# A change to a kernel

A Trainium2 kernel in Tile. Each change is traced through the code before it is run; then its result is given, and at the end why.

## The inputs

The reference program's inputs, by name, type and shape:

~~~text
x: float32 [4, 512, 512]
ctx_2048: float32 [4, 1024, 512]
mask_BxS2_bk0: bool [4, 1024]
g_xattn: float32 [2]
g_ffn: float32 [2]
L0_ffn_router_w: float32 [8, 512]
L0_ffn_wg: float32 [8, 512, 512]
L0_ffn_wu: float32 [8, 512, 512]
L0_ffn_wd: float32 [8, 512, 512]
L1_xattn_Wq: float32 [512, 512]
L1_xattn_bq: float32 [512]
L1_xattn_Wk: float32 [512, 512]
L1_xattn_bk: float32 [512]
L1_xattn_Wv: float32 [512, 512]
L1_xattn_bv: float32 [512]
L1_xattn_Wo: float32 [512, 512]
L1_xattn_bo: float32 [512]
L1_ffn_w1: float32 [8, 512, 2048]
L1_ffn_b1: float32 [8, 2048]
L1_ffn_w2: float32 [8, 2048, 512]
L1_ffn_b2: float32 [8, 512]
~~~

## The kernel

This version passes the check below. Parts that the changes do not touch are left out, as marked.

~~~python
from contextlib import ExitStack
import concourse.bass as bass
import concourse.tile as tile
from concourse import mybir
from concourse.masks import make_identity
from concourse._compat import with_exitstack
FP = mybir.dt.float32
BF = mybir.dt.bfloat16
F8 = mybir.dt.float8e4
U8 = mybir.dt.uint8
U32 = mybir.dt.uint32
AF = mybir.ActivationFunctionType
ALU = mybir.AluOpType
AX = mybir.AxisListType
PSUM = bass.MemoryType.PSUM
P = 128
MAGIC = 12582912.0
NEG = -1.0e30
LN_EPS = 1e-5
# ... lines 20 to 47 left out
):
    nc = tc.nc
    B, S, D = x.shape
    M = mem.shape[1]
    E = wgT.shape[0]
    F = w1.shape[2]
    NT = S // P
    NK = D // P
    NM = M // P
    NF = F // P
    NH = 16
    HD = D // NH
    CAP = S // E
    HALF = 512
    def pool(stack, name, bufs=1, side=None, space=None):
        kw = {"name": name, "bufs": bufs}
        if side is not None:
            kw["side"] = side
        if space is not None:
# ... lines 67 to 72 left out
    ident_bf = const.tile([P, P], BF, tag="ident_bf", name="ident_bf")
# ... lines 74 to 81 left out
    xs = []
    for b in range(B):
        xt = xpool.tile([P, NT, D], FP, tag=f"x{b}", name=f"x{b}")
        xs.append(xt)
    gates = const.tile([P, 4], FP, tag="gates", name="gates")
    graw = const.tile([P, 4], FP, tag="graw", name="graw")
    nc.gpsimd.dma_start(out=graw[:, 0:2], in_=g_xattn.to_broadcast([P, 2]))
    nc.gpsimd.dma_start(out=graw[:, 2:4], in_=g_ffn.to_broadcast([P, 2]))
    gate_x0, gate_x1 = gates[:, 0:1], gates[:, 1:2]
    gate_f0, gate_f1 = gates[:, 2:3], gates[:, 3:4]
# ... lines 92 to 104 left out
    nc.gpsimd.memset(eps_c, LN_EPS)
    stat = pool(ctx, "stat", bufs=3)
    mv_of = {}
    def ln_part(b, j, tag):
        if j == 0:
            mv_of[b] = stat.tile([P, NT, 2], FP, tag="mv", name=f"mv_{tag}_{b}", bufs=6)
        bn = stat.tile([P, 6], FP, tag="bn", name=f"bn_{tag}_{b}_{j}")
        nc.vector.bn_stats(bn, xs[b][:, j, :])
        nc.vector.bn_aggr(mv_of[b][:, j, :], bn)
    def tables(var, w, tag):
        lv = stat.tile([P, w], FP, tag=f"lv{w}", name=f"lv_{tag}")
        nc.scalar.activation(lv, var, AF.Ln, bias=eps_c)
        r0 = stat.tile([P, w], FP, tag=f"r0{w}", name=f"r0_{tag}", bufs=4)
        nc.scalar.activation(r0, lv, AF.Exp, scale=-0.5)
        return r0
    def newton(var, r0, w, tag, eng):
        ve = stat.tile([P, w], FP, tag=f"ve{w}", name=f"ve_{tag}")
        eng.tensor_scalar(ve, var, LN_EPS, None, ALU.add)
        q1 = stat.tile([P, w], FP, tag=f"q1{w}", name=f"q1_{tag}")
        q2 = stat.tile([P, w], FP, tag=f"q2{w}", name=f"q2_{tag}")
        rstd = stat.tile([P, w], FP, tag=f"rstd{w}", name=f"rstd_{tag}", bufs=6)
        if w == 1:
            eng.tensor_scalar(q1, r0, r0, ve, ALU.mult, ALU.mult)
        else:
            q0 = stat.tile([P, w], FP, tag=f"q0{w}", name=f"q0_{tag}")
# ... lines 130 to 132 left out
        eng.tensor_tensor(rstd, q2, r0, ALU.mult)
        return rstd
    def rsqrt(var, w, tag, eng):
        return newton(var, tables(var, w, tag), w, tag, eng)
    def ln_stats(b, tag, eng):
        mv = mv_of.pop(b)
        return mv[:, :, 0], rsqrt(mv[:, :, 1], NT, f"{tag}_{b}", eng)
    def normalise(dst, b, j, mean, rstd):
        nc.vector.tensor_scalar(
            dst, xs[b][:, j, :], mean, rstd, ALU.subtract, ALU.mult
        )
    def evacuate(i, dst, src):
        if i % 2:
            nc.vector.tensor_copy(dst, src)
        else:
            nc.scalar.copy(dst, src)
    ET = mybir.EngineType
    NQ = B * NT
    NS = NQ + E - 1
# ... lines 152 to 158 left out
    y_d = tc.dram_tile([NS * P, D], FP, name="y_d")
    wmean = sortp.tile([P, 3, E], FP, tag="wmean", name="wmean")
    oh_all = sortp.tile([P, NQ, E], BF, tag="oh_all", name="oh_all")
    rank_all = sortp.tile([P, NQ], FP, tag="rank_all", name="rank_all")
    ws_all = sortp.tile([P, 2, NS], FP, tag="ws_all", name="ws_all")
    widx = sortp.tile([P, NS], U32, tag="widx", name="widx")
    ridx = sortp.tile([P, NS], U32, tag="ridx", name="ridx")
    pos = const.tile([P, NQ], U32, tag="pos", name="pos")
    earlier = sortp.tile([P, P], BF, tag="earlier", name="earlier")
# ... lines 168 to 172 left out
    ones_b = sortp.tile([P, P], BF, tag="ones_b", name="ones_b")
# ... lines 174 to 183 left out
    first = sortp.tile([P, NS], FP, tag="first", name="first")
    nc.gpsimd.iota(
        first, pattern=[[P, NS]], base=0, channel_multiplier=0,
        allow_small_or_imprecise_dtypes=True,
    )
    first_lane = sortp.tile([P, NS], FP, tag="first_lane", name="first_lane")
    nc.gpsimd.iota(
        first_lane, pattern=[[P, NS]], base=0, channel_multiplier=1,
        allow_small_or_imprecise_dtypes=True,
    )
    upto = sortp.tile([P, E, E], FP, tag="upto", name="upto")
    nc.gpsimd.memset(upto, 0.0)
# ... lines 196 to 202 stand in the diff
    def fetch_row(back, b, j):
        t = ((b - 1) % B) * NT + j
        nc.gpsimd.indirect_dma_start(
            out=back, out_offset=None, in_=y_d[:, :],
            in_offset=bass.IndirectOffsetOnAxis(ap=pos[:, t : t + 1], axis=0),
        )
        back_of[b, j] = back
    def add_row(b, j, eng):
        xt = xs[b][:, j, :]
        eng.tensor_tensor(xt, xt, back_of.pop((b, j)), ALU.add)
    row_stats = {}
    def row_0(j):
        add_row(0, j, nc.vector)
        bn = stat.tile([P, 6], FP, tag="bn", name=f"bn_r_{j}")
        nc.vector.bn_stats(bn, xs[0][:, j, :])
        mv = stat.tile([P, 2], FP, tag="mv1", name=f"mv_r_{j}", bufs=4)
        nc.vector.bn_aggr(mv, bn)
        row_stats[j] = mv, tables(mv[:, 1:2], 1, f"r_{j}")
    late_stack = ctx.enter_context(ExitStack())
    memc = pool(late_stack, "memc")
# ... lines 223 to 226 left out
    def ln_tile(n, tag):
        b, j = place_of(n)
        bn = sst.tile([P, 6], FP, tag="bn", name=f"bn_{tag}_{n}")
        nc.vector.bn_stats(bn, xs[b][:, j, :])
        mv = sst.tile([P, 2], FP, tag="mv1", name=f"mv_{tag}_{n}")
        nc.vector.bn_aggr(mv, bn)
        ve = sst.tile([P, 1], FP, tag="ve1", name=f"ve_{tag}_{n}")
        nc.vector.tensor_scalar(ve, mv[:, 1:2], LN_EPS, None, ALU.add)
        lv = sst.tile([P, 1], FP, tag="lv1", name=f"lv_{tag}_{n}")
        nc.scalar.activation(lv, mv[:, 1:2], AF.Ln, bias=eps_t)
        r0 = sst.tile([P, 1], FP, tag="r01", name=f"r0_{tag}_{n}")
        nc.scalar.activation(r0, lv, AF.Exp, scale=-0.5)
        q0 = sst.tile([P, 1], FP, tag="q01", name=f"q0_{tag}_{n}")
        nc.vector.tensor_scalar(q0, r0, r0, ve, ALU.mult, ALU.mult)
        q1 = sst.tile([P, 1], FP, tag="q11", name=f"q1_{tag}_{n}")
        nc.vector.tensor_scalar(q1, q0, -0.5, 1.5, ALU.mult, ALU.add)
        rstd = sst.tile([P, 1], FP, tag=f"rs1{tag}", name=f"rstd_{tag}_{n}", bufs=4)
        nc.vector.tensor_scalar(rstd, q1, r0, None, ALU.mult)
        return mv, rstd
    def normalise_tile(dst, n, mv, rstd):
        b, j = place_of(n)
        nc.vector.tensor_scalar(
            dst, xs[b][:, j, :], mv[:, 0:1], rstd, ALU.subtract, ALU.mult
        )
    with ExitStack() as st:
        rawp = pool(st, "raw")
        wk = pool(st, "a_work", bufs=2)
        ps_s = pool(st, "a_ps_s", bufs=1, space=PSUM)
        ps_p = pool(st, "a_ps_p", bufs=2, space=PSUM)
        ps_1 = pool(st, "a_ps_1", bufs=1, space=PSUM)
# ... lines 257 to 260 left out
        mem_of, raw_of, asum_of, xn_of, xnT_of, pr_of, prT_of, s_of = (
# ... lines 262 to 265 left out
        def load_x(p):
            b = place_of(p * NT)[0]
            nc.sync.dma_start(out=xs[b], in_=x[b].rearrange("(t p) d -> p t d", p=P))
        def load_memT(p):
# ... lines 270 to 274 left out
            mk8 = wk.tile([P, M], U8, tag="mk8", name=f"mk8_{b}", bufs=1)
            nc.sync.dma_start(out=mk8, in_=mask[b : b + 1, :].to_broadcast([P, M]))
            mem_of[p] = [t, None, mk8, None, None]
        def load_first():
# ... lines 279 to 282 left out
            mk8 = wk.tile([P, M], U8, tag="mk8", name=f"mk8_{b}", bufs=1)
            nc.scalar.dma_start(out=mk8, in_=mask[b : b + 1, :].to_broadcast([P, M]))
            t = memp.tile([P, NK, M], FP, tag="memT", name=f"memT_{b}", bufs=1)
            m = memp.tile([P, NM, D], FP, tag="mem", name=f"mem_{b}")
            nc.sync.dma_start(out=xs[b][:, 0, :], in_=x_0[:, 0, :])
            for h in range(M // HALF):
# ... lines 289 to 293 left out
                nc.sync.dma_start(
                    out=xs[b][:, 1 + 2 * h : min(3 + 2 * h, NT), :],
# ... lines 296 to 305 left out
        def set_mask(p):
            mk8 = mem_of[p][2]
            bias = wk.tile([P, M], FP, tag="mbias", name=f"mbias_{p}")
            if p == 0:
                nc.vector.tensor_scalar(bias, mk8, -1.0, -NEG / scale0, ALU.add, ALU.mult)
            else:
                nc.scalar.activation(
                    bias, mk8, AF.Copy, scale=-NEG / scale0, bias=NEG / scale0
                )
            mem_of[p][3] = bias
        def set_valid(p):
            valid = sst.tile([P, 1], FP, tag="valid", name=f"valid_{p}")
            gv = sst.tile([P, 1], FP, tag="gv", name=f"gv_{p}")
            if p == 0:
                nc.vector.tensor_reduce(valid, mem_of[p][2], AX.X, ALU.max)
            else:
                junk = rawp.tile([P, NK * D], BF, tag="junk", name=f"junk_mk_{p}", bufs=1)
                nc.scalar.activation(junk[:, 0:M], mem_of[p][2], AF.Abs, accum_out=valid)
            nc.vector.tensor_scalar(gv, valid, 1.0, gate_x0, ALU.min, ALU.mult)
            mem_of[p][4] = gv
# ... lines 326 to 339 left out
        def weight_sum(q):
            asum = sst.tile([P, 1], FP, tag="asum", name=f"asum_{q}")
            junk = rawp.tile([P, NK * D], BF, tag="junk", name=f"junk_{q}", bufs=1)
            nc.scalar.activation(junk, raw_of[q], AF.Abs, accum_out=asum)
            asum_of[q] = asum
        def weight_scale(q):
            e, k = divmod(q, 3)
            tot = ps_1.tile([P, 512], FP, tag="tot", name=f"tot_{q}")
            nc.tensor.matmul(
                tot[:, 0:1], lhsT=ones, rhs=asum_of.pop(q), start=True, stop=True
            )
            m = wmean[:, k, e : e + 1]
            nc.vector.tensor_scalar(
                m, tot[:, 0:1], 1.0 / (D * D), Q_EPS, ALU.mult, ALU.max
# ... lines 354 to 359 left out
        def weight_store(q):
            e, k = divmod(q, 3)
            t = rawp.tile([P, NK * D], F8, tag="tern", name=f"t_{q}", bufs=3)
            nc.scalar.activation(t, raw_of.pop(q), AF.Copy, bias=-MAGIC, saturate=False)
# ... lines 364 to 366 left out
        def prepare(n):
            mv, rstd = ln_tile(n, "a")
            xn = wk.tile([P, D], FP, tag="xn", name=f"a_xn_{n}")
            normalise_tile(xn, n, mv, rstd)
            xn_of[n] = xn
        def turn_x(n):
            xn = xn_of.pop(n)
            tp = ps_1.tile([P, NK, P], FP, tag="tpx", name=f"a_tp_{n}")
            for k in range(NK):
                nc.tensor.transpose(tp[:, k, :], xn[:, bass.ts(k, P)], ident)
            xnT = wk.tile([P, NK, P], FP, tag="xnT", name=f"a_xnT_{n}")
            nc.scalar.copy(xnT, tp)
            xnT_of[n] = xnT
        def scores(n):
            xnT, memT_t = xnT_of.pop(n), mem_of[n // NT][0]
            s_ps = ps_s.tile([P, M], FP, tag="s", name=f"a_s_{n}")
# ... lines 383 to 390 left out
        def softmax(n):
            bias = mem_of[n // NT][3]
            pr = wk.tile([P, M], FP, tag="pr", name=f"a_pr_{n}")
            mx = sst.tile([P, 1], FP, tag="mx", name=f"a_mx_{n}")
            nc.vector.tensor_tensor_reduce(
                out=pr, in0=s_of.pop(n), in1=bias, scale=scale0, scalar=-3.0e38,
# ... lines 397 to 401 left out
            nc.scalar.activation(pr, pr, AF.Exp, bias=nmx, accum_out=rs)
            pr_of[n] = pr, rs
        def turn_p(n):
            pr = pr_of[n][0]
            prT = wk.tile([P, NM, P], FP, tag="prT", name=f"a_prT_{n}")
            for h in range(NM // 4):
                tp = ps_p.tile([P, 4, P], FP, tag="tp", name=f"a_tp2_{n}_{h}")
                for c in range(4):
                    nc.tensor.transpose(tp[:, c, :], pr[:, bass.ts(h * 4 + c, P)], ident)
                nc.scalar.copy(prT[:, bass.ts(h, 4), :], tp)
            prT_of[n] = prT
        def readout(n, between=None):
            prT, mem_t = prT_of.pop(n), mem_of[n // NT][1]
            o_ps = ps_1.tile([P, D], FP, tag="o", name=f"a_o_{n}")
            for c in range(NM):
# ... lines 417 to 420 left out
                if between is not None:
                    between(c)
            return o_ps
        def finish(n, o_ps):
            b, j = place_of(n)
            rr = sst.tile([P, 1], FP, tag="rr", name=f"a_rr_{n}")
            nc.vector.reciprocal(rr, pr_of.pop(n)[1])
            co = sst.tile([P, 1], FP, tag="co", name=f"a_co_{n}")
            nc.vector.tensor_tensor(co, rr, mem_of[n // NT][4], ALU.mult)
            nc.vector.scalar_tensor_tensor(
                xs[b][:, j, :], o_ps, co, xs[b][:, j, :], ALU.mult, ALU.add
            )
        def early_keys(ps, h, ks=range(NK)):
            for k in ks:
                nc.tensor.matmul(
                    ps[:, bass.ts(h, HALF)], lhsT=proj["k"][:, k, 0:P],
                    rhs=mem_of[B - 1][0][:, k, bass.ts(h, HALF)],
# ... lines 438 to 440 left out
        def route_1(n):
            mv, rstd = ln_tile(n, "b")
            xn = wk.tile([P, D], FP, tag="bxn", name=f"b_xn_{n}")
            normalise_tile(xn, n, mv, rstd)
            am = sst.tile([P, 1], FP, tag="am", name=f"b_am_{n}")
            nc.vector.tensor_reduce(am, xn, AX.X, ALU.max, apply_absolute_value=True)
            route_of[n] = xn, am
        def route_2(n):
            xn, am = route_of[n]
            tp = ps_1.tile([P, NK, P], FP, tag="tpx", name=f"b_tp_{n}")
            for k in range(NK):
                nc.tensor.transpose(tp[:, k, :], xn[:, bass.ts(k, P)], ident)
            xnT = wk.tile([P, NK, P], FP, tag="bxnT", name=f"b_xnT_{n}", bufs=1)
            nc.scalar.copy(xnT, tp)
# ... lines 455 to 460 left out
            row = wk.tile([P, RW], U8, tag="row", name=f"b_row_{n}", bufs=3)
            nc.vector.tensor_scalar(xn, xn, sx, MAGIC, ALU.mult, ALU.add)
            nc.vector.tensor_scalar(
                row[:, 0 : 2 * D].bitcast(BF), xn, -MAGIC, 127.0, ALU.add, ALU.min
# ... lines 465 to 471 left out
        def route_3(n):
            xnT, row = route_of[n]
            lg_ps = ps_1.tile([P, 512], FP, tag="lg", name=f"b_lgp_{n}")
# ... lines 475 to 488 left out
        def route_4(n):
            nonlocal oh_sum
            oh = oh_all[:, n, :]
            rk_ps = ps_1.tile([P, 512], FP, tag="lg", name=f"b_rkp_{n}")
# ... lines 493 to 504 left out
            else:
                total = sst.tile([P, E], BF, tag="oh_sum", name=f"b_ohsum_{n}")
# ... lines 507 to 520 left out
            row = route_of.pop(n)[1]
            nc.gpsimd.indirect_dma_start(
                out=rows_d[:, :], out_offset=bass.IndirectOffsetOnAxis(ap=to[:, :], axis=0),
                in_=row[:, :], in_offset=None,
            )
        NWT = 3 * E
        def some_weights(h):
            q = h - 2
            if 0 <= q < NWT:
                weight_store(q)
            if 4 <= q + 4 < NWT + 4:
                weight_load(q + 4)
            if 0 <= q + 1 < NWT:
                weight_scale(q + 1)
# ... lines 535 to 540 stand in the diff
        h = 0
        for n in range(-2, NQ):
            if 0 <= n < NQ:
                turn_p(n)
            if 0 <= n - 3 < NQ:
                route_4(n - 3)
            if n >= 0:
                some_weights(h)
                h += 1
            if 0 <= n - 1 < NQ:
                route_1(n - 1)
            if 0 <= n + 1 < NQ:
# ... lines 553 to 569 stand in the diff
                some_weights(h)
                h += 1
            if n == NQ - 1:
                break
            if 0 <= n < NQ:
                finish(n, readout(n))
            if 0 <= n - 1 < NQ:
                route_2(n - 1)
            if n >= -1 and (n + 5) % NT == 0 and n + 5 < NQ:
                load_x((n + 5) // NT)
                load_memT((n + 5) // NT)
# ... lines 581 to 583 left out
            if n >= 0 and (n + 3) % NT == 0 and n + 3 < NQ:
                set_valid((n + 3) // NT)
# ... lines 586 to 596 left out
        k0_ps = ps_s.tile([P, M], FP, tag="s", name="c_k_0")
# ... lines 598 to 605 left out
        v_all = memp.tile([P, NM, D], FP, tag="memT", name="c_v", bufs=1)
        acc_all = memp.tile([P, 4, 2, S], FP, tag="mem", name="c_acc")
        nc.scalar.activation(kT_all[:, 0, :], k0_ps, AF.Identity, bias=bk_t[:, 0:1])
    wk_t, wv_t, wq_t, wo_t = (proj[k] for k in "kvqo")
    memT_of = {0: mem_of[B - 1][0]}
    with ExitStack() as st:
        wk = pool(st, "b_work", bufs=2)
        wt_p = pool(st, "b_wt", bufs=3)
        ps_1 = pool(st, "b_ps_1", bufs=1, space=PSUM)
        ps_g = pool(st, "b_ps_g", bufs=2, space=PSUM)
# ... lines 616 to 620 left out
        def per_tile(v):
            return v.unsqueeze(1).to_broadcast([P, NS, v.shape[-1]])
        def keys_0(o, n, ps, ks=range(NK)):
            for k in ks:
                nc.tensor.matmul(
                    ps, lhsT=wk_t[:, k, bass.ts(o, P)],
                    rhs=memT_of[0][:, k, bass.ts(n, HALF)],
                    start=(k == 0), stop=(k == NK - 1),
                )
            if k == NK - 1:
                nc.scalar.activation(
                    kT_all[:, o, bass.ts(n, HALF)], ps, AF.Identity, bias=bk_t[:, o : o + 1]
                )
        def values_0(c, ps, ks=range(NK)):
            for k in ks:
                nc.tensor.matmul(
                    ps, lhsT=memT_of[0][:, k, bass.ts(c, P)], rhs=wv_t[:, k, :],
                    start=(k == 0), stop=(k == NK - 1),
                )
            if k == NK - 1:
                nc.scalar.copy(v_all[:, c, :], ps)
# ... lines 642 to 645 left out
            )
            if k == NK - 1:
                nc.vector.tensor_tensor(bo_t, bo_t, ps, ALU.add)
        def bank(tag, name):
            return ps_g.tile(
                [P, D], FP, tag=tag, name=f"c_{name}", bufs=2 if tag[0] == "g" else 1
            )
        def some_terms(n):
            if n % NK == 0:
                filled.append(bank("fill", f"fill_{n}"))
            m, k = divmod(n, NK)
# ... lines 657 to 663 stand in the diff
        )
        def fetch(i):
            row = wk.tile([P, RW], U8, tag="row", name=f"b_row_{i}", bufs=4)
            nc.gpsimd.indirect_dma_start(
                out=row[:, :], out_offset=None, in_=rows_d[:, :],
                in_offset=bass.IndirectOffsetOnAxis(ap=ridx[:, i : i + 1], axis=0),
            )
            row_of[i] = row
        def fetch_w(i):
            wt = wt_p.tile([P, 3 * NK * D], U8, tag="wt", name=f"b_wt_{i}", bufs=6)
            nc.gpsimd.indirect_dma_start(
# ... lines 675 to 678 left out
        values_0(0, bank("y", "vp_0"))
        keys_0(1, 0, bank("g0", "k_1a"))
        k_1b = bank("g1", "k_1b")
        keys_0(1, 1, k_1b, range(0, 2))
# ... lines 683 to 695 left out
        over = small([P, NS, E - 1], "over")
        nc.vector.tensor_tensor(
            over, first.unsqueeze(2).to_broadcast([P, NS, E - 1]),
            per_tile(ends[:, 0 : E - 1]), ALU.is_ge,
        )
        expert = small([P, NS], "expert")
# ... lines 702 to 707 left out
        ohs = small([P, NS, E], "ohs")
        nc.vector.tensor_tensor(
            ohs, per_tile(iota_e), expert.unsqueeze(2).to_broadcast([P, NS, E]), ALU.is_equal
# ... lines 711 to 718 left out
        picked = small([P, NS, E], "picked")
        nc.vector.tensor_tensor(picked, ohs, per_tile(last), ALU.mult)
        lim = small([P, NS], "lim")
        nc.vector.tensor_reduce(lim, picked, AX.X, ALU.add)
        nc.vector.tensor_tensor(picked, ohs, per_tile(base), ALU.mult)
        row_i = small([P, NS], "row_i")
# ... lines 725 to 727 left out
        def turn(src, tag, i, copy):
            tp = ps_1.tile([P, NK, P], BF, tag=f"t{tag[0]}", name=f"b_tp_{tag}_{i}")
            for k in range(NK):
                nc.tensor.transpose(tp[:, k, :], src[:, bass.ts(k, P)], ident_bf)
            dst = wk.tile([P, NK, P], BF, tag=tag, name=f"b_{tag}_{i}")
            copy(dst, tp)
            return dst
        def up(i):
            xT, w = xT_of.pop(i), wt_of[i]
            gu = []
            for m in range(2):
                ps = ps_g.tile([P, D], FP, tag=f"g{m}", name=f"b_g{m}_{i}")
                for k in range(NK):
                    nc.tensor.matmul(
                        ps, lhsT=xT[:, k, :], rhs=w[:, m, k, :],
# ... lines 743 to 752 left out
        def square(i):
            r = wk.tile([P, D], FP, tag="r", name=f"b_r_{i}")
# ... lines 755 to 757 left out
        def gate(i):
            r = h_of[i]
            h = wk.tile([P, D], FP, tag="h", name=f"b_h_{i}", bufs=3)
            nc.vector.tensor_tensor(h, gu_of.pop(i)[1], r, ALU.mult)
            hm = sst.tile([P, 1], FP, tag="hm", name=f"b_hm_{i}")
            nc.vector.tensor_reduce(hm, h, AX.X, ALU.max, apply_absolute_value=True)
            c1 = c_of.pop(i)
# ... lines 765 to 768 left out
            kh = sst.tile([P, 1], FP, tag="kh", name=f"b_kh_{i}", bufs=4)
            nc.vector.tensor_scalar(kh, rh, 127.0, c1, ALU.mult, ALU.mult)
            cg = sst.tile([P, 1], FP, tag="cg", name=f"b_cg_{i}", bufs=6)
            nc.gpsimd.tensor_tensor(cg, hc, ws_all[:, 1, i : i + 1], ALU.mult)
            h_of[i], cg_of[i] = (h, kh), cg
        def whole_1(i):
            h, kh = h_of[i]
            nc.scalar.activation(h, h, AF.Identity, bias=magic, scale=kh)
        def whole_2(i):
            h, _ = h_of.pop(i)
# ... lines 779 to 786 stand in the diff
                    y_ps, lhsT=hT[:, k, :], rhs=w[:, 2, k, :],
                    start=(k == 0), stop=(k == NK - 1),
                )
            y_of[i] = y_ps
        def store_y(i):
            y = wk.tile([P, D], FP, tag="y", name=f"b_ys_{i}", bufs=3)
            nc.scalar.activation(y, y_of.pop(i), AF.Copy, scale=cg_of.pop(i))
            nc.sync.dma_start(out=y_d[bass.ts(i, P), :], in_=y)
        fetch(0)
        fetch_w(1)
# ... lines 797 to 802 left out
        nc.gpsimd.tensor_scalar(
            wsc[:, 1], wmean[:, 2], 1.0 / 127.0, gate_f0, ALU.mult, ALU.mult
        )
        for k in range(2):
            nc.vector.tensor_tensor(picked, ohs, per_tile(wsc[:, k]), ALU.mult)
            nc.vector.tensor_reduce(ws_all[:, k, :], picked, AX.X, ALU.add)
        mine = small([P, NQ, E], "mine")
        nc.vector.tensor_tensor(
            mine, oh_all, off.unsqueeze(1).to_broadcast([P, NQ, E]), ALU.mult
        )
# ... lines 813 to 820 stand in the diff
            hT = None
            if 0 <= i - 3 < NS:
                hT = turn(hi_of.pop(i - 3), "hT", i - 3, nc.vector.tensor_copy)
            if 0 <= i - 4 < NS:
                store_y(i - 4)
            if 0 <= i - 2 < NS:
                whole_1(i - 2)
                whole_2(i - 2)
            if 0 <= i < NS:
                up(i)
                scales(i)
                square(i)
            if i + 1 < NS:
                row = row_of[i + 1][:, 0 : 2 * D].bitcast(BF)
                xT_of[i + 1] = turn(row, "xT", i + 1, nc.scalar.copy)
                if i == -1:
# ... lines 837 to 861 stand in the diff
        normal_0(0)
        values_0(2, bank("g0", "vp_2"))
        row_0(2)
        normal_0(1)
        row_0(3)
        normal_0(2)
        normal_0(3)
    sort_stack.close()
    with ExitStack() as st:
        big = pool(st, "c_big")
        wk = pool(st, "c_work", bufs=2)
        class Ring:
            def __init__(self, pool_, count):
                self.pool_, self.count, self.given = pool_, count, 0
            def tile(self, shape, dtype, tag, name):
                self.given += 1
                return self.pool_.tile(
                    shape, dtype, tag=f"{tag}{self.given % self.count}", name=name, bufs=1
                )
        ps_s = ps_t = Ring(pool(st, "c_ps_r", bufs=1, space=PSUM), 7)
# ... lines 882 to 888 left out
        NG = B * NK
        U = 16
        AHEAD = 21
        LAG = 4
        T0 = NG * U - AHEAD + 1
        R0 = T0 - 15
        ones_bf = big.tile([P, P], BF, tag="ones_bf", name="c_ones_bf")
        nc.gpsimd.memset(ones_bf, 1.0)
        pieces = []
        for i in range(2):
            t = big.tile([P, NT, 4, HD], BF, tag=f"pc{i}", name=f"c_pc_{i}")
            nc.gpsimd.memset(t, 0.0)
            pieces.append(t)
# ... lines 902 to 923 stand in the diff
            for k in range(NK):
                nc.tensor.transpose(tp[:, k, :], xn[:, bass.ts(k, P)], ident)
            for i in range(2):
                evacuate(i // by_act, xnT_of[b][i][:, :, bass.ts(j, P)], tp[:, 2 * i : 2 * i + 2, :])
        def project_q(b):
            xnT = xnT_of.pop(b)
            for o in range(NK):
                ps = ps_s.tile([P, 512], FP, tag="s", name=f"c_q_{b}_{o}")
                for k in range(NK):
                    nc.tensor.matmul(
# ... lines 934 to 936 left out
                qT = big.tile([P, S], FP, tag="qT", name=f"c_qT_{b}_{o}", bufs=6)
# ... lines 938 to 941 left out
        open_of = {}
        def part(h):
            return range(NK) if h is None else range(2 * h, 2 * h + 2)
        def project_k(g, n, h=None):
            b, o = divmod(g, NK)
            if h != 1:
                open_of["k", g, n] = ps_s.tile([P, 512], FP, tag="s", name=f"c_k_{g}_{n}")
            ps = open_of["k", g, n]
            for k in part(h):
                nc.tensor.matmul(
                    ps, lhsT=wk_t[:, k, bass.ts(o, P)],
                    rhs=memT_of[b][:, k, bass.ts(n, HALF)],
                    start=(k == 0), stop=(k == NK - 1),
                )
            if h == 0:
                return
            del open_of["k", g, n]
            nc.scalar.activation(
                kT_of[g][:, bass.ts(n, HALF)], ps, AF.Identity, bias=bk_t[:, o : o + 1]
            )
        def project_v(b, c, h=None):
            if h != 1:
                open_of["v", b, c] = ps_s.tile([P, 512], FP, tag="s", name=f"c_vp_{b}_{c}")
            ps = open_of["v", b, c]
            for k in part(h):
                nc.tensor.matmul(
                    ps, lhsT=memT_of[b][:, k, bass.ts(c, P)], rhs=wv_t[:, k, :],
                    start=(k == 0), stop=(k == NK - 1),
                )
            if h == 0:
                return
            del open_of["v", b, c]
            nc.scalar.copy(v_all[:, c, :], ps)
        def project_out(b):
            for j in range(NT):
                ps = ps_s.tile([P, 512], FP, tag="s", name=f"c_out_{b}_{j}")
# ... lines 978 to 982 left out
                y = wk.tile([P, D], FP, tag="xn", name=f"c_y_{b}_{j}")
                nc.vector.tensor_tensor(y, ps, bo_t, ALU.add)
                nc.vector.scalar_tensor_tensor(
                    xs[b][:, j, :], y, gate_x1, xs[b][:, j, :], ALU.mult, ALU.add
                )
        def score_pairs(t):
# ... lines 989 to 993 left out
            u = t + AHEAD
            if u < NG * U:
# ... lines 996 to 998 left out
                if ks == 0:
                    mxn_of[gs] = stat.tile(
# ... lines 1001 to 1007 left out
            ):
                if kind == "s":
                    s_of[i] = ps_s.tile([P, HALF], FP, tag="s", name=f"c_s_{u}_{i}")
                else:
                    t_of[i] = ps_t.tile([P, S], FP, tag="s", name=f"c_t_{t}_{i}")
# ... lines 1013 to 1039 left out
        def split_maxima(g):
            mxn, pc = mxn_of.pop(g), pieces[g % 2]
            mm = stat.tile([P, NT, 4], FP, tag="cmm", name=f"c_mm_{g}")
            nc.vector.tensor_reduce(mm, mxn, AX.X, ALU.max)
            nm = stat.tile([P, NT, 4], FP, tag="cnm", name=f"c_nm_{g}")
# ... lines 1045 to 1049 left out
        def turn_maxima(g):
            tp = ps_s.tile([P, NT, P], BF, tag="s", name=f"c_mtp_{g}")
# ... lines 1052 to 1055 left out
            mT = wk.tile([P, S], BF, tag="mT", name=f"c_mT_{g}")
            nc.scalar.copy(mT, tp.rearrange("p j q -> p (j q)"))
            mT_of[g] = mT
        def weigh(g, c, h):
            b, o = divmod(g, NK)
            hs = bass.ts(h, S // 2)
            for i in range(4):
                nc.tensor.matmul(
                    o_bank[i * HD : (i + 1) * HD, hs],
# ... lines 1065 to 1068 left out
            if c == NM - 1 and h == 1:
                ou_of[g] = wk.tile([P, S], FP, tag="ou", name=f"c_ou_{g}", bufs=1)
                nc.scalar.copy(ou_of[g], o_bank)
        one_chain = [g for g in range(2, NG - 2) if g not in (3, 7)]
        chains = []
        def add_chunks(t):
# ... lines 1075 to 1082 left out
            if c == 1 or c == 5 and g not in one_chain:
                turn = chains.count(p) % 2
                chains.append(p)
                acc = acc_all[:, 2 * turn + p]
# ... lines 1087 to 1091 left out
        def sum_chunks(g, h):
            ps = ps_s.tile([P, S], FP, tag="s", name=f"c_sum_{g}_{h}")
# ... lines 1094 to 1107 left out
            if h == 0 or g in one_chain:
                rec_of[g] = wk.tile([P, S], FP, tag="rec", name=f"c_rec_{g}", bufs=1)
                nc.scalar.copy(rec_of[g], ps)
            else:
                nc.vector.tensor_tensor(rec_of[g], rec_of[g], ps, ALU.add)
        def divide(g, q):
            rq = rec_of[g][:, bass.ts(q, P)]
            nc.vector.reciprocal(rq, rq)
            if q == NT - 1:
                oT = big.tile([P, S], FP, tag="oT", name=f"c_oT_{g}", bufs=5)
                eng = nc.vector if g == NG - 2 else nc.gpsimd
                eng.tensor_tensor(oT, ou_of.pop(g), rec_of[g], ALU.mult)
                oT_of[g] = oT
        out_of, tp_of = {}, {}
        def reuse_memory():
            t = memc.tile([P, 2, NK, D], FP, tag="memT", name="c_wo_d_w", bufs=1)
            nc.sync.dma_start(out=t[:, 0], in_=WoT.rearrange("(k p) o -> p k o", p=P))
            nc.sync.dma_start(
                out=t[:, 1], in_=w1[0, :, 0:D].rearrange("(k p) f -> p k f", p=P)
# ... lines 1127 to 1140 stand in the diff
                xn, xs[b][:, j, :], mean, rstd, ALU.subtract, ALU.mult
            )
            return xn
        def turn_d(pool_, tag, b, j, xn, eng):
            tp = pool_.tile([P, NK, P], FP, tag=tag, name=f"d_tp_{b}_{j}")
            for k in range(NK):
                nc.tensor.transpose(tp[:, k, :], xn[:, bass.ts(k, P)], ident)
            if eng is None:
                return tp
            leave_d(tp, b, j, eng)
        def leave_d(tp, b, j, eng):
            dst = d_xnT[:, :, b, bass.ts(j, P)]
            if eng is nc.scalar:
                nc.scalar.copy(dst, tp)
            else:
                nc.vector.tensor_copy(dst, tp)
        def ln_last(j):
            bn = stat.tile([P, 6], FP, tag="bn", name=f"bn_e_{j}")
            nc.vector.bn_stats(bn, xs[B - 1][:, j, :])
            mv = stat.tile([P, 2], FP, tag="mv1", name=f"mv_e_{j}", bufs=4)
            nc.vector.bn_aggr(mv, bn)
            return mv[:, 0:1], rsqrt(mv[:, 1:2], 1, f"e_{j}", nc.vector)
        def out_begin(j):
            ps = ps_s.tile([P, 512], FP, tag="s", name=f"c_out_{B - 1}_{j}")
# ... lines 1165 to 1170 left out
        def out_end(j):
# ... lines 1172 to 1175 left out
            xt = xs[B - 1][:, j, :]
            nc.vector.scalar_tensor_tensor(
                xt, out_of.pop(j), gate_x1, xt, ALU.mult, ALU.add
            )
        def divide_last(j, ps):
            q = bass.ts(j, P)
            g = NG - 1
            if j == 0:
                oT_of[g] = big.tile([P, S], FP, tag="oT", name=f"c_oT_{g}", bufs=5)
            rq = rec_of[g][:, q]
            nc.vector.tensor_tensor(rq, rq, ps[:, q], ALU.add)
            nc.vector.reciprocal(rq, rq)
            nc.vector.tensor_tensor(oT_of[g][:, q], ou_of[g][:, q], rq, ALU.mult)
        LEAD = AHEAD + 2
        early = {}
        for i, (f, args) in enumerate(
# ... lines 1192 to 1206 stand in the diff
                if d % (NK * U) == 0 and 1 <= d // (NK * U) < B:
                    b = d // (NK * U)
                    normalise_q(b, j)
                d = t + LEAD + NT - j
                if d % (NK * U) == 0 and 1 <= d // (NK * U) < B:
                    turn_q(d // (NK * U), j)
            if (t + LEAD) % U == 0 and 0 <= t + LEAD < NG * U:
                g = (t + LEAD) // U
                if g >= NK:
                    for q in range(NT):
                        divide((t - 24) // U, q)
# ... lines 1218 to 1222 left out
                    for j in range(NT):
                        ln_part(b, j, tag)
                if g % NK == 0:
                    project_q(g // NK)
                if g >= NK:
                    project_k(g, 0)
                    project_k(g, 1)
            d = t - R0
            if 2 <= d < 14:
                leave_d(
                    tp_of.pop(d - 2), *divmod(d - 2, NT), (nc.vector, nc.scalar)[d % 2]
# ... lines 1234 to 1263 stand in the diff
                add_chunks(t)
            if (t + 2) % U == 0 and 0 <= (t + 2) // U < NG:
                turn_maxima((t + 2) // U)
            if 0 <= t - LAG < NG * U:
                g, k = divmod(t - LAG, U)
                if k == 0 and g % NK == 0 and g:
                    for c in range(NM):
                        project_v(g // NK, c)
                if t < T0:
                    weigh(g, k // 2, k % 2)
                elif t % 2 == 0:
# ... lines 1275 to 1277 left out
            if 0 <= d < 12:
                b, j = divmod(d, NT)
                tp_of[d] = turn_d(ps_s, "s", b, j, xn_of.pop((b, j)), None)
# ... lines 1281 to 1283 left out
            if (t + LEAD) % (NK * U) == (NK - 1) * U and 0 <= t:
                b = (t + LEAD) // (NK * U) + 1
                if b < B:
# ... lines 1287 to 1298 left out
            if 0 <= d < 4 * NT and d % 4 == 0:
                xt = xs[B - 1][:, d // 4, :]
                nc.gpsimd.tensor_tensor(xt, xt, bo_t, ALU.add)
        out_begin(0)
        ps = sum_chunks(NG - 1, 1)
# ... lines 1304 to 1307 left out
        xn = normal_d(B - 1, 0, *ln_last(0))
# ... lines 1309 to 1313 left out
        turn_d(ps_s, "s", B - 1, 0, xn, nc.scalar)
# ... lines 1315 to 1317 left out
    with ExitStack() as st:
        wp = pool(st, "d_w", bufs=8)
        wk = pool(st, "d_work", bufs=2)
# ... lines 1321 to 1326 left out
        for j in range(1, NT):
            xn = normal_d(B - 1, j, *ln_last(j))
            turn_d(ps_t, "tp", B - 1, j, xn, (nc.vector, nc.scalar)[j % 2])
        for e in range(E):
            w1c, w2c = [], []
            for n in range(NW):
# ... lines 1333 to 1335 left out
                t = wp.tile([P, NK, FW], FP, tag="w", name=f"d_w1_{e}_{n}")
# ... lines 1337 to 1340 left out
            for n in range(NW):
                t = wp.tile([P, NF // NW, D], FP, tag="w", name=f"d_w2_{e}_{n}")
# ... lines 1343 to 1346 left out
            b2_t = wk.tile([P, D], FP, tag="b2", name=f"d_b2_{e}")
            nc.gpsimd.dma_start(out=b2_t, in_=b2[e : e + 1, :].to_broadcast([P, D]))
            hT = wk.tile([P, NF, B * CAP], FP, tag="hT", name=f"d_hT_{e}")
            for f in range(NF):
                ps = ps_h.tile([P, 512], FP, tag="h", name=f"d_h_{e}_{f}")
                n, fo = divmod(f, NF // NW)
                for k in range(NK):
                    nc.tensor.matmul(
                        ps[:, 0 : B * CAP],
# ... lines 1356 to 1359 left out
                nc.scalar.activation(
                    hT[:, f, :], ps[:, 0 : B * CAP], AF.Gelu, bias=b1_t[:, e, f : f + 1]
# ... lines 1362 to 1365 left out
            for half in range(B * CAP // P):
                last = e == E - 1 and half == B * CAP // P - 1
                for o in ((slice(0, D // 2), slice(D // 2, D)) if last else (slice(0, D),)):
                    ps = ps_o.tile([P, D], FP, tag="o", name=f"d_o_{e}_{half}_{o.start}")
                    for f in range(NF):
                        n, fo = divmod(f, NF // NW)
                        nc.tensor.matmul(
                            ps[:, o], lhsT=hT[:, f, bass.ts(half, P)], rhs=w2c[n][:, fo, o],
# ... lines 1374 to 1377 left out
                    elif half == 0:
                        nc.vector.tensor_scalar(b2_t, b2_t, gate_f1, None, ALU.mult)
                        for b in range(B):
                            xt = xs[b][rows, j, :]
                            nc.vector.tensor_tensor(xt, xt, b2_t[rows, :], ALU.add)
                    for i in range(P // CAP):
                        b = half * (P // CAP) + i
                        nc.vector.scalar_tensor_tensor(
                            xs[b][rows, j, o], ps[i * CAP : (i + 1) * CAP, o], gate_f1[rows, :],
                            xs[b][rows, j, o], ALU.mult, ALU.add,
                        )
                        if r0 + CAP == P:
                            eng = nc.sync if e == E - 1 else nc.gpsimd
                            eng.dma_start(
                                out=out[b, bass.ts(j, P), o], in_=xs[b][:, j, o]
                            )
def kernel(**inputs):
# ... lines 1395 to 1398 left out
    E, _, F = a["L1_ffn_w1"].shape
# ... lines 1400 to 1425 left out
    args = [
        nc.dram_tensor(k, v.shape, mybir.dt.from_np(v.dtype), kind="ExternalInput").ap()
        for k, v in arrays.items()
    ]
    args.append(nc.dram_tensor("out_0", a["x"].shape, FP, kind="ExternalOutput").ap())
    with tile.TileContext(nc) as tc:
        flamingo_kernel(tc, *args)
    r = run_bass_kernel_spmd(nc, [arrays], core_ids=[0])
    return r.results[0]["out_0"]
~~~

## The check

Each version is built for the chip and then run in the instruction-level simulator with its race detector on. The run must end, and the outputs must be finite and agree with the reference within bounds. A version can fail by a data race, a semaphore race, a deadlock, NaN or inf, wrong values, a read of memory that it has not written, or a refusal by the build. The simulator fills memory that was never written with NaN and refuses most reads of bytes that still belong to an earlier tile. Tile gives a tile its slot at its first write; tiles of one tag take their slots in the order in which the code first writes them, while other ready work may be reordered; a deadlock over slots is found when the kernel is built. The race detector takes semaphore waits and drains, with what follows from them, as order. Queue order serves between TensorE's matmuls and transposes, except in the row-tile case below; on another engine it does not order a compute instruction's write after an earlier compute instruction's read, whatever the distance. It also counts as data races, when nothing orders them, two engines on one PSUM bank and 32-partition quadrant, reads included; two matmuls from different row tiles of one tiling mode into one bank and quadrant; and two Pool instructions in which different Q7 cores both read or both write the same 16 partitions, the cores being counted from each operand's start partition. A wait on an engine's compute instruction covers its earlier compute instructions. Most reads of SBUF or PSUM bytes last written under another tensor's name are refused, padding included.

## Change 1, to the kernel above

~~~diff
--- before.py
+++ after.py
@@ -196,7 +196,7 @@
     for e in range(E):
         nc.gpsimd.memset(upto[:, e, 0 : e + 1], 1.0)
     eps_t = sortp.tile([P, 1], FP, tag="eps", name="eps_t")
-    nc.gpsimd.memset(eps_t, LN_EPS)
+    nc.vector.memset(eps_t, LN_EPS)
     def place_of(n):
         return (n // NT + 1) % B, n % NT
     back_of = {}
@@ -535,6 +535,15 @@
             if 0 <= q + 2 < NWT:
                 weight_sum(q + 2)
         load_first()
+        def warm(n, count):
+            tot = ps_1.tile([P, 512], FP, tag="tot", name=f"tot_pe_{n}")
+            for i in range(count):
+                nc.tensor.matmul(
+                    tot, lhsT=idle[:, 0:P], rhs=idle, start=(i == 0), stop=(i == count - 1)
+                )
+        idle = rawp.tile([P, 512], BF, tag="idle", name="idle_pe", bufs=1)
+        nc.vector.memset(idle, 1.0)
+        warm(0, 18)
         nc.scalar.preload_act_table_set("natural_log_exp_and_others")
         prepare(0)
         set_mask(0)
@@ -553,17 +562,19 @@
                 scores(n + 1)
             if n + 2 < NQ:
                 turn_x(n + 2)
+            if n == -1:
+                warm(1, 10)
             if n == -2:
                 for q in range(4):
                     weight_load(q, nc.scalar)
-                nc.scalar.activation(gates, graw, AF.Tanh)
-                nc.scalar.preload_act_table_set("natural_log_exp_and_others")
-            if n == -1:
-                set_valid(0)
             if 0 <= n + 1 < NQ:
                 softmax(n + 1)
             if n + 3 < NQ:
                 prepare(n + 3)
+            if n == 0:
+                nc.scalar.activation(gates, graw, AF.Tanh)
+                nc.scalar.preload_act_table_set("natural_log_exp_and_others")
+                set_valid(0)
             if 0 <= n - 2 < NQ - 3:
                 route_3(n - 2)
             if n >= 0 and n % 4 != 3:
@@ -657,7 +668,7 @@
             if m == 1:
                 output_bias(filled[-1], k)
             else:
-                values_0(3 + m, filled[-1], range(k, k + 1))
+                values_0((3, None, 5, 4)[m], filled[-1], range(k, k + 1))
         filled = []
         wt_of, row_of, xT_of, gu_of, h_of, c_of, hi_of, cg_of, y_of = (
             {}, {}, {}, {}, {}, {}, {}, {}, {}
@@ -779,8 +790,10 @@
             hi = wk.tile([P, D], BF, tag="hi", name=f"b_hi_{i}", bufs=3)
             nc.vector.tensor_scalar(hi, h, -MAGIC, 127.0, ALU.add, ALU.min)
             hi_of[i] = hi
-        def down(i, hT):
-            y_ps = ps_g.tile([P, D], FP, tag="y", name=f"b_y_{i}", bufs=1)
+        def down(i, hT, tag="y"):
+            y_ps = ps_g.tile(
+                [P, D], FP, tag=tag, name=f"b_y_{i}", bufs=1 if tag == "y" else 2
+            )
             w = wt_of.pop(i)
             for k in range(NK):
                 nc.tensor.matmul(
@@ -813,8 +826,8 @@
         posf = small([P, NQ], "posf")
         nc.vector.tensor_reduce(posf, mine, AX.X, ALU.add)
         nc.vector.tensor_tensor(pos, posf, rank_all, ALU.add)
-        terms_at = [0, 1, 2] + [4 + 2 * m for m in range(9)]
-        for i in range(-1, NS + 4):
+        terms_at = [0, 1, 2] + [i for i in range(4, NS) if i % 3]
+        for i in range(-1, NS):
             if 3 <= i + 3 < NS:
                 fetch(i + 3)
                 fetch_w(i + 3)
@@ -837,25 +850,42 @@
                     keys_0(1, 1, k_1b, range(2, NK))
             if i in terms_at:
                 some_terms(terms_at.index(i))
-            if i == NS:
-                k_2a = bank("g0", "k_2a")
-                keys_0(2, 0, k_2a, range(0, 2))
-            if i == NS + 1:
-                keys_0(2, 0, k_2a, range(2, NK))
-            if i == NS + 2:
-                k_2b = bank("g1", "k_2b")
-                keys_0(2, 1, k_2b, range(0, 1))
             if hT is not None:
                 down(i - 3, hT)
             if 0 <= i < NS:
                 gate(i)
-        keys_0(2, 1, k_2b, range(1, NK))
+        i = NS - 1
+        whole_1(i - 1)
+        hT = turn(hi_of.pop(i - 2), "hT", i - 2, nc.scalar.copy)
+        store_y(i - 3)
+        k_2a = bank("g0", "k_2a")
+        keys_0(2, 0, k_2a, range(0, 1))
+        down(i - 2, hT)
+        keys_0(2, 0, k_2a, range(1, 2))
+        whole_1(i)
+        whole_2(i - 1)
+        whole_2(i)
+        store_y(i - 2)
+        hT = [
+            turn(hi_of.pop(i - 1), "hT", i - 1, nc.vector.tensor_copy),
+            turn(hi_of.pop(i), "xT", i, nc.vector.tensor_copy),
+        ]
+        down(i - 1, hT[0], "g1")
+        down(i, hT[1], "g0")
+        store_y(i - 1)
+        store_y(i)
+        keys_0(2, 0, k_2a, range(2, NK))
+        keys_0(2, 1, bank("g1", "k_2b"))
         for j in range(NT):
             fetch_row(acc_all[:, j, 1, :], 0, j)
         def normal_0(j):
             mv, r0 = row_stats.pop(j)
             rstd = newton(mv[:, 1:2], r0, 1, f"c_{j}", nc.vector)
-            normalise(acc_all[:, j, 0, :], 0, j, mv[:, 0:1], rstd)
+            nmr = stat.tile([P, 1], FP, tag="nmr1", name=f"nmr_r_{j}")
+            nc.vector.tensor_scalar(nmr, mv[:, 0:1], rstd, -1.0, ALU.mult, ALU.mult)
+            nc.scalar.activation(
+                acc_all[:, j, 0, :], xs[0][:, j, :], AF.Identity, bias=nmr, scale=rstd
+            )
         row_0(0)
         values_0(1, bank("y", "vp_1"))
         row_0(1)
@@ -902,22 +932,33 @@
         kT_of = {g: kT_all[:, g % NK, :] for g in range(NG)}
         qT_of, oT_of = {}, {}
         mxn_of, mT_of, e_of, acc_of, ou_of, rec_of = {}, {}, {}, {}, {}, {}
-        stats_of, rstd_of, xn_of, xnT_of = {}, {}, {}, {}
+        rstd_of, xn_of, xnT_of = {}, {}, {}
         o_bank = ps_o.tile([P, S], FP, tag="o", name="c_o")
         def load_memory(b):
             t = memc.tile([P, NK, M], FP, tag="memT", name=f"c_memT_{b}", bufs=1)
             nc.sync.dma_start(out=t, in_=memT[b].rearrange("(k p) m -> p k m", p=P))
             memT_of[b] = t
-        def normalise_q(b, j, mean=None, rstd=None):
+        def normal_act(tag, b, j):
+            xn = wk.tile([P, D], FP, tag="xn", name=f"{tag}_xn_{b}_{j}")
+            rstd, nmr = rstd_of[tag, b]
+            nc.scalar.activation(
+                xn, xs[b][:, j, :], AF.Identity, bias=nmr[:, j : j + 1],
+                scale=rstd[:, j : j + 1],
+            )
+            return xn
+        def row_scales(tag, b):
+            mean, rstd = ln_stats(b, tag, nc.gpsimd)
+            nmr = stat.tile([P, NT], FP, tag=f"nmr{tag}", name=f"nmr_{tag}_{b}", bufs=B - 1)
+            nc.gpsimd.tensor_tensor(nmr, mean, rstd, ALU.mult)
+            nc.gpsimd.tensor_scalar(nmr, nmr, -1.0, None, ALU.mult)
+            rstd_of[tag, b] = rstd, nmr
+        def normalise_q(b, j):
             if j == 0:
                 xnT_of[b] = [
                     big.tile([P, 2, S], FP, tag="e", name=f"c_xnT_{b}_{i}", bufs=EB)
                     for i in range(2)
                 ]
-            xn_of[b, j] = wk.tile([P, D], FP, tag="xn", name=f"c_xn_{b}_{j}")
-            if mean is None:
-                mean, rstd = (v[:, j : j + 1] for v in stats_of[b])
-            normalise(xn_of[b, j], b, j, mean, rstd)
+            xn_of[b, j] = normal_act("c", b, j)
         def turn_q(b, j, by_act=1):
             xn = xn_of.pop((b, j))
             tp = ps_s.tile([P, 4, P], FP, tag="s", name=f"c_tpx_{b}_{j}")
@@ -1127,14 +1168,6 @@
             )
             xt = w3p.tile([P, NK, B, S], FP, tag="w3", name="d_xnT")
             return t[:, 0], t[:, 1], xt
-        def normal_d_act(b, j):
-            xn = wk.tile([P, D], FP, tag="xn", name=f"d_xn_{b}_{j}")
-            rstd, nmr = rstd_of[b]
-            nc.scalar.activation(
-                xn, xs[b][:, j, :], AF.Identity, bias=nmr[:, j : j + 1],
-                scale=rstd[:, j : j + 1],
-            )
-            return xn
         def normal_d(b, j, mean, rstd):
             xn = wk.tile([P, D], FP, tag="xn", name=f"d_xn_{b}_{j}")
             nc.vector.tensor_scalar(
@@ -1192,15 +1225,17 @@
             [(project_v, (0, c)) for c in (6, 7)] + [(project_k, (3, n)) for n in range(2)]
         ):
             for h in range(2):
-                early[4 * i + 2 * h - AHEAD + 1] = (f, args, h)
+                if (i, h) != (0, 0):
+                    early[4 * i + 2 * h - AHEAD + 1] = (f, args, h)
         stats_at = {89: ("c", 2), 121: ("d", 0), 153: ("c", 3), 185: ("d", 1), 217: ("d", 2)}
-        project_v(0, 4)
         xnT_of[0] = [
             big.tile([P, 2, S], FP, tag="e", name=f"c_xnT_0_{i}", bufs=EB) for i in range(2)
         ]
         for j in range(NT):
             xn_of[0, j] = acc_all[:, j, 0, :]
             turn_q(0, j, 2 if j < NT - 1 else 1)
+            if j == 1:
+                project_v(0, 6, 0)
         for t in range(-LEAD, NG * U + LAG):
             for j in range(NT):
                 d = t + LEAD + NT + 1 - j
@@ -1234,30 +1269,28 @@
                 )
             if 0 <= d < 12:
                 b, j = divmod(d, NT)
-                xn_of[b, j] = normal_d_act(b, j)
+                xn_of[b, j] = normal_act("d", b, j)
             if t >= -AHEAD and (t < T0 or t % 2 == 0):
                 score_pairs(t)
             if t - 1 in stats_at:
                 tag, b = stats_at[t - 1]
-                stats_of[b] = mean, rstd = ln_stats(b, tag, nc.gpsimd)
-                if tag == "d":
-                    nmr = stat.tile([P, NT], FP, tag="nmr", name=f"nmr_{b}", bufs=B - 1)
-                    nc.gpsimd.tensor_tensor(nmr, mean, rstd, ALU.mult)
-                    nc.gpsimd.tensor_scalar(nmr, nmr, -1.0, None, ALU.mult)
-                    rstd_of[b] = rstd, nmr
+                row_scales(tag, b)
             if t in early:
                 f, args, h = early[t]
                 f(*args, h)
             for b, w, d in [(1, 4, t + LEAD)] + [(b, 8, t + 84 - b * NK * U) for b in (2, 3)]:
                 if 0 <= d < 4 * w and d % w == 0:
-                    back = wk.tile([P, D], FP, tag="xn", name=f"b_back_{b}_{d}")
+                    back = (
+                        acc_all[:, d // w, 0, :] if b == 1 else
+                        wk.tile([P, D], FP, tag="xn", name=f"b_back_{b}_{d}")
+                    )
                     fetch_row(back, b, d // w)
                 if 0 <= d < 4 * w and d % w == w // 2 + 1:
                     add_row(b, d // w, nc.gpsimd)
                 if b == 1 and w < d < 5 * w and d % w == 1:
                     ln_part(b, d // w - 1, "c")
                 if b == 1 and d == 4 * w + 3:
-                    stats_of[b] = ln_stats(b, "c", nc.gpsimd)
+                    row_scales("c", b)
             if (t + 6) % U == 0 and 0 <= (t + 6) // U < NG:
                 split_maxima((t + 6) // U)
             if 0 <= t < NG * U:
~~~

### Trace

1. Hunks in order.
- `eps_t` memset moves from Pool to Vector.
- `warm`, `idle` (rawp, [P,512] bf16, 1 KiB) and `warm(0, 18)` are added, writing PSUM tag `tot`.
- The score loop gains `warm(1, 10)` at n=-1. Tanh moves from n=-2 to n=0, and `set_valid(0)` from n=-1 to n=0.
- The `values_0` index becomes `(3, None, 5, 4)[m]`.
- `down` takes a tag.
- `terms_at` changes and the expert loop ends at NS.
- The last tiles are unrolled (tags y, g0, g1, xT, hT). `normal_0` moves to ScalarE with a new tag `nmr1`.
- `stats_of` goes; `normal_act` and `row_scales` come, with tags `nmrc`, `nmrd`.
- `normal_d_act` goes.
- `early` loses (0,0), `project_v(0, 4)` goes, and `project_v(0, 6, 0)` is called after j=1.
- `back` for b=1 becomes `acc_all[:, d // w, 0, :]`.

2. Sizes. `acc_all` is [P,4,2,S] and is indexed by j in range(NT); xt and HALF=512 agree with S=D=512, so NT=NK=4. Batches 2 and 3 are named next to 1, and `T0 = NG * U - AHEAD + 1` with stats at 217 fits NG=16, B=4, so NQ=16. `some_weights` is called 16+12=28 times, so q reaches 25, which fits NWT=24, E=8. NS is then 23.

3. `eps_t`: a [P,1] fp32 SBUF memset on Vector is legal. It comes before every `ln_tile`, and Tile supplies the wait for ScalarE's bias read.

4. `warm`. Who writes `idle` before the matmul? `nc.vector.memset(idle, 1.0)` stands before `warm(0, 18)`, and the closure resolves at the call. Both operands are bf16, and the output is 512 fp32 = one bank, as the Trainium skill's PSUM page requires. start is set only at i=0. Nothing reads `tot_pe_*`. The tag has one slot: tot_pe_0, tot_pe_1, tot_0 are all TensorE writes over the full array, so queue order serves. tot_0 starts with start=True. No PSUM tag is added.

5. Tanh and `set_valid(0)` at n=0. The printed reader of `gate_x0` is `set_valid`, and its result is first read by `finish(0, ...)`, later in the same n=0 trip. `mem_of[0][4]` is set by then. Whether an omitted line reads `gates` at n=-1 cannot be seen.

6. `mk8` has `bufs=1`. `load_memT(1)` runs at n=-1, since (n+5)%4==0, and writes the `mk8` of p=1. Before the change `set_valid(0)` read the `mk8` of p=0 ahead of it; now that read comes one trip later. Does this give stale bytes or a cycle? A slot passes on only when every accessor of the `mk8` of p=0 has finished, so the DMA waits for `tensor_reduce(valid, mem_of[p][2], ...)`. That reduce needs only the `mk8` of p=0; the gate enters in the following `tensor_scalar`, which needs graw's Pool-queue DMA. Between n=-1 and n=0 nothing needs batch data of p=1: `prepare(3)` reads p=0, and p=1 is first prepared at n=1. The waits run one way and the DMA is only delayed.

7. `terms_at`. i in 4..22 not divisible by 3: 4,5,7,8,10,11,13,14,16,17,19,20,22 = 13; with 0,1,2 that is 16. `divmod(n, 4)` gives m=0..3 with k=0..3 each. m=0 is chunk 3, m=1 the bias, m=2 chunk 5, m=3 chunk 4, closed at i=22 by k==3. Chunks 0, 1, 2 have their own calls; 6 and 7 are in `early`. All eight are written once. `fill` has one bank, and each closes before the next opens.

8. Tail. At i=22 the loop has done hT 19, store_y(18), whole 20, up(22), down(19), gate(22). Then come whole_1(21), hT 20, store_y(19), down(20) in y, whole_1(22), whole_2(21), whole_2(22), store_y(20), hT 21 and 22, down(21), down(22), and store_y for both. Each tile passes each stage once, and each `pop` finds its key. hi has 3 slots: hi_22 takes the slot of hi_19, which its transpose at i=22 has released. h holds 20,21,22 in 3.

9. Banks. g0 has 2 slots: g0_21 and g0_22. k_2a takes 21's and stays open; y_22 takes 22's after its read in square. g1: y_21 takes 21's and k_2b takes 22's. Does y_22 wait on k_2a? No, its slot comes from g0_22. The later `bank("g0", "vp_2")` waits on a finished tile. k_2a's parts are range(0,1), (1,2), (2,4): start once, stop once, its own bank. `down` in g tags asks for bufs=2, the pool's default. hT 22 uses tp tag `tx` and SBUF tag `xT`, both of the shape of their own uses; the xT_21 slot is free after up(21).

10. `normal_0`: nmr = mean·rstd·(-1), and Identity gives x·rstd + nmr = (x-mean)·rstd. `nmr1` is written and read in the same call. The scale and bias [P,1] operands are legal by the Trainium skill's ScalarE page ("[128,1] per-partition pointer operands"). The difference is one of rounding.

11. `row_scales`. c is called for b=1 at d=19 (t=-4), b=2 at t=90, b=3 at t=154. `normalise_q(b, 0)` comes at t=36, 100, 164. d is called at t=122, 186, 218, and `normal_act("d", ...)` starts at R0=221. Each precedes its reader. Each nmr tag has 3 allocations in B-1=3 slots; rstd4 has 6 in 6. The key (tag, b) keeps c and d apart. The printed lines leave no reader of `stats_of`.

12. `project_v(0, 6, 0)` and the ring of 7. Ring counts: turn_q 0 and 1 take 1 and 2, chunk 6 takes 3, turn_q 2 and 3 take 4 and 5, `project_q(0)` at t=-23 takes 6..9. The next, at t=-21 in `score_pairs`, is 10, and 10%7=3: the bank of chunk 6, whose second half is issued only at t=-18. Is that a deadlock? Tile 10 waits for chunk 6's release, and the release waits for the h=1 matmuls and the copy into v_all[:, 6]. Those matmuls need `memT_of[0]`, `wv_t` and a bank already held. They allocate nothing, and nothing in them comes from the scores. First writes within a tag keep code order; other ready work may go ahead. So the h=1 matmuls go ahead on TensorE, ScalarE copies, and tile 10 gets the bank.

13. The step 12 reuse crosses row tiling if the scores run in 32-row tiles. The ScalarE read of the bank stands between, so the new write waits on that read and with it on the old matmuls. No conflict. `early[-18]` finds `open_of["v", 0, 6]`, since i=0 is (project_v, (0, 6)).

14. `back` in `acc_all[:, j, 0, :]`. This slice holds normalised x of batch 0, read by `turn_q(0, j)` for all j before the t loop; the gather at d=0,4,8,12 follows in the code, so the write-after-read is tracked. `add_row` reads at d=3,7,11,15, i.e. up to t=-8. `add_chunks` writes acc_all only in the later main trips. The shape is [P,512], as with the existing `fetch_row(acc_all[:, j, 1, :], ...)`. xn loses four users.

15. Space: 1 KiB in rawp and a few tiny stat tiles; a total cannot be formed from the printed lines.

16. Weighing. No printed line yields a fault. The riskiest places are the wrap of the ring over the open chunk 6, closed by `if h != 1:` (the second half allocates nothing and can run ahead), and the delayed read of the `mk8` of p=0, closed by the slot release. What remains is the unseen SBUF total and unseen readers of `gates`. A pass is the forecast.

Verdict before the run: it passes the check (chance of passing: 82 in 100).

### Result

The version deadlocked.

~~~text
DeadlockException: Deadlock detected!
Tile c_memT_1_5278 (needed by I-5279, InstDMACopy from kernel.py::939) is waiting for a slot of tag 'memT' of pool 'memc' (bufs=1); all of that tag's slots are held by memT_0_1521.
Tile c_s_0_0_4542 (needed by I-4544, InstMatmult from kernel.py::1061) is waiting for a slot of tag 's3' of pool 'c_ps_r' (bufs=1); all of that tag's slots are held by c_vp_0_6_4493.
If the tiles on a line above must be live at the same time, raise bufs= for their tag or give some of them another tag.
  line 1464, in kernel: with tile.TileContext(nc) as tc:
~~~

## Trying a fix

The message's last wait is c_s_0_0 for slot s3, held by c_vp_0_6. Recounted from the code: two turn_q tiles, then chunk 6 as tile 3, two more turn_q tiles, four in project_q(0), so the first score at t=-21 is tile 10, and 10 % 7 = 3. The change opened chunk 6 before the loop but left its second half at t=-18, after that score. Step 12 counted this, then let the second half run ahead; the build did not, likely through an ordering in left-out lines. The wait of c_memT_1 for memT_0 follows, since chunk 6 and later work still read memT_0. With chunk 6 opened as tile 3, the second half has to stand before tile 10. At t=-22 it does, and the early opening is kept. The other split tiles close before the ring wraps.

~~~diff
--- before.py
+++ after.py
@@ -1227,5 +1227,5 @@
             for h in range(2):
                 if (i, h) != (0, 0):
-                    early[4 * i + 2 * h - AHEAD + 1] = (f, args, h)
+                    early[4 * i + 2 * h - AHEAD + 1 if i else -AHEAD - 1] = (f, args, h)
         stats_at = {89: ("c", 2), 121: ("d", 0), 153: ("c", 3), 185: ("d", 1), 217: ("d", 2)}
         xnT_of[0] = [
~~~

The loop starts at t=-23, where project_q(0) takes tiles 6 to 9. At t=-22 the second half closes chunk 6 and copies it out, and only at t=-21 does tile 10 ask for s3. No tile is added, so space is unchanged. The later ring phase is that of the failing version. What remains is a fault that the deadlock hid: a race, or a left-out reader of gates or stats_of. A pass is likely. Chance of passing: 85 in 100.

The patched version passed the check.

The run confirms that closing chunk 6 before tile 10 cures the deadlock; the patched version was not run on a chip. It does not show why the build kept the second half back: "likely through an ordering in left-out lines" is a guess. The early opening stays, but the filler between scores at t=-18 is given up. Closing chunk 6 after the last `turn_q`, before the loop, would be another place, untested.

## Why change 1 failed

A ring tile must not come round again, in code order, before its last use, unless the build is known to move that use ahead. This comes from the message together with the count, not from a general reordering rule of a skill page.

On a chip. The build stops while the instructions are being ordered, so no program exists and nothing reaches a chip.

The trace in hindsight. Step 12 found the exact pair and the tag, then closed it wrongly: "So the h=1 matmuls go ahead on TensorE". It took the permission that ready work "may be reordered" as a guarantee that the scheduler would pull later matmuls past a score matmul waiting for its slot.

The printed code gave a warning. In the kernel before the change `early` opened chunk 6 at t=-20 and closed it at t=-18, with only the `score_pairs` calls of t=-19 and t=-18 between. With likely 32 score tiles of a head group (4 heads, 4 query tiles, 2 halves of the keys) over `U = 16` trips, that is likely four ring tiles, short of a wrap. The change puts six tiles between the opening and the reuse, and the seventh is the reuse.

Step 13 is right that the new write waits on the ScalarE read of the bank. That wait is one side of the deadlock, and the step does not ask whether the read can ever be reached. Step 16 named the wrap as riskiest, yet leaned on `if h != 1:`, which shows only that the second half allocates nothing.

To carry over. When a change moves the opening or the last use of a tile of a ring with one slot per tag, or adds ring tiles between them, count the ring's `tile` calls after the opening and before that last use in code order. If the count reaches the ring's length and the engine of that last use issues its instructions in the order written, as in a `manual_schedule` region, treat a slot deadlock as likely and do not count on later work being moved ahead.
